# A change to a kernel

A Trainium2 kernel in raw Bass. Each change is traced through the code before it is run; then its result is given, and at the end why.

## The inputs

From the reference program:

~~~python
kernel_name = 'mk_seq_preln_d1_jaxref_r2_aa6592'
_drawn_inputs = setup_inputs
def setup_inputs(seed: int=0):
    np.random.seed(seed)
    _w = jnp.asarray
    def _L0_attn_setup():
        import jax, jax.numpy as jnp
        import numpy as np
        BATCH, SEQ, D_MODEL = (4, 1024, 512)
        D_STATE, D_CONV = (16, 4)
        def _silu(u):
            return u * jax.nn.sigmoid(u)
        key = jax.random.key(seed)
        ks = jax.random.split(key, 6)
        s = 0.02
        x = jax.random.normal(ks[0], (BATCH, SEQ, D_MODEL), jnp.float32)
        in_proj_w = jax.random.normal(ks[1], (2 * D_MODEL, D_MODEL), jnp.float32) * s
        conv_w = jax.random.normal(ks[2], (D_MODEL, D_CONV), jnp.float32) * s
        conv_b = jax.random.normal(ks[3], (D_MODEL,), jnp.float32) * s
        x_proj_w = jax.random.normal(ks[4], (2 * D_STATE + 1, D_MODEL), jnp.float32) * s
        A_log = jnp.log(jnp.broadcast_to(jnp.arange(1, D_STATE + 1, dtype=jnp.float32), (D_MODEL, D_STATE)))
        D_param = jnp.ones((D_MODEL,), jnp.float32)
        out_proj_w = jax.random.normal(ks[5], (D_MODEL, D_MODEL), jnp.float32) * s
        return {'x': x, 'in_proj_w': in_proj_w, 'conv_w': conv_w, 'conv_b': conv_b, 'x_proj_w': x_proj_w, 'A_log': A_log, 'D_param': D_param, 'out_proj_w': out_proj_w}
    _L0_attn_in = _L0_attn_setup()
    def _L0_ffn_setup():
        import jax, jax.numpy as jnp
        import numpy as np
        TOP_K = 2
        EPS = 1e-10
        key = jax.random.key(seed)
        k1, k2, k3, k4 = jax.random.split(key, 4)
        B, S, H, E = (4, 1024, 512, 8)
        tokens = jax.random.normal(k1, (B, S, H), dtype=jnp.float32)
        router_w = jax.random.normal(k2, (E, H), dtype=jnp.float32) * (1.0 / np.sqrt(H))
        router_b = jax.random.normal(k3, (E,), dtype=jnp.float32) * 0.01
        expert_weights = jax.random.normal(k4, (E, H, H), dtype=jnp.float32) * (1.0 / np.sqrt(H))
        return {'tokens': tokens, 'router_w': router_w, 'router_b': router_b, 'expert_weights': expert_weights}
    _L0_ffn_in = _L0_ffn_setup()
    _d = {'L0_attn_x': _L0_attn_in['x'], 'L0_attn_in_proj_w': _L0_attn_in['in_proj_w'], 'L0_attn_conv_w': _L0_attn_in['conv_w'], 'L0_attn_conv_b': _L0_attn_in['conv_b'], 'L0_attn_x_proj_w': _L0_attn_in['x_proj_w'], 'L0_attn_A_log': _L0_attn_in['A_log'], 'L0_attn_D_param': _L0_attn_in['D_param'], 'L0_attn_out_proj_w': _L0_attn_in['out_proj_w'], 'L0_ffn_router_w': _L0_ffn_in['router_w'], 'L0_ffn_router_b': _L0_ffn_in['router_b'], 'L0_ffn_expert_weights': _L0_ffn_in['expert_weights']}
    _x0 = _d['L0_attn_x']
    _d['L0_attn_x'] = jax.random.normal(jax.random.fold_in(jax.random.key(seed), 1), (8, 1024, 512), dtype=_x0.dtype)
    del _x0
    return _d
def setup_inputs(seed=0):
    import zlib
    import numpy as np
    out = dict(_drawn_inputs(seed))
    spreads = {'L0_attn_D_param': (1.0, 0.6)}
    factors = {'L0_attn_in_proj_w': 2.886,
     'L0_attn_conv_w': 3.533,
     'L0_attn_conv_b': 3.38,
     'L0_attn_x_proj_w': 8.0,
     'L0_attn_A_log': 8.0,
     'L0_attn_out_proj_w': 2.727}
    for name, (base, spread) in spreads.items():
        noise = np.random.default_rng([zlib.crc32(name.encode()), seed]).standard_normal(out[name].shape)
        drawn = base * np.exp(spread * noise) if base else spread * noise
        out[name] = jnp.asarray(drawn.astype(out[name].dtype))
    for name, factor in factors.items():
        out[name] = (out[name] * factor).astype(out[name].dtype)
    return out
~~~

## The kernel

This version passes the check below. Parts that the changes do not touch are left out, as marked.

~~~python
import concourse.bass as bass
from concourse import mybir
from contextlib import ExitStack
def mamba_moe_kernel(nc, x, in_w, conv_w, conv_b, xp_w, a_log, d_param, out_w,
                     router_w, router_b, expert_w, out):
    fp32 = mybir.dt.float32
    u32 = mybir.dt.uint32
    i32 = mybir.dt.int32
    AX = mybir.AxisListType
    ALU = mybir.AluOpType
    ACT = mybir.ActivationFunctionType
    P = 128
    TOKENS, D = x.shape
    SEQ = 1024
    T = 512
    Q = T // P
    C = D // P
    N = a_log.shape[1]
    TAPS = conv_w.shape[1]
    E = expert_w.shape[0]
    BLOCKS = TOKENS // T
    BATCHES = TOKENS // SEQ
    LN_EPS = 1e-5
    EPS = 1e-10
    ROWS = 2
    UR = 4
    M = 2 * C
    TOP = 2
    SQ = SEQ // P
    CAP = SEQ
    XT = TOP * SQ + E
    HALF_XT = XT // 2
    REGION = E * CAP
    RESULTS = XT * P
    prep = {n: [] for n in range(N)}
    post = {n: [] for n in range(N)}
    prep[3] += [("load_x", 0), ("load_x", 1)]
    prep[5] += [("norm_stat", 0), ("norm_rstd", 0), ("norm_stat", 1), ("norm_rstd", 1),
                ("norm_apply", 0), ("norm_apply", 1), ("norm_T", 0), ("norm_T", 1), ("load_x", 2), ("load_x", 3),
                ("norm_evict", 0), ("norm_evict", 1)]
    prep[6] += [("norm_stat", 2), ("norm_rstd", 2), ("norm_stat", 3), ("norm_rstd", 3),
                ("norm_apply", 2), ("norm_apply", 3), ("norm_T", 2), ("norm_T", 3),
                ("norm_evict", 2), ("norm_evict", 3), ("conv_edge", 0)]
    for m, (n, later) in enumerate([(6, 7), (7, 7), (7, 8), (8, 8), (8, 9), (9, 10), (9, 10), (10, 11)]):
        prep[n].append(("project", m))
        prep[later].append(("project_evict", m))
        if m < C:
            prep[later].append(("conv", m))
    prep[11] += [("silu", 0)]
    prep[12] += [("dt_project", 0), ("b_project", 0)]
    prep[13] += [("dt_exp", 0), ("dt_plus", 0), ("b_scale", 0), ("b_store", 0),
                 ("c_project", 0), ("c_project", 1)]
    prep[14] += [("c_evict", 0), ("c_evict", 1)]
    post[0] += [("load_res", 0), ("load_res", 1),
                ("y_T", 0), ("y_T", 1), ("y_skip", 0), ("y_skip", 1), ("y_T", 2), ("y_T", 3),
                ("y_gate", 0), ("y_gate", 1), ("y_skip", 2), ("y_skip", 3), ("y_gate", 2), ("y_gate", 3)]
    route = [[("residual", q), ("rstd2", q), ("norm2", q), ("norm2_T", q), ("norm2_evict", q), ("router", q),
              ("gate_logits", q), ("gate_exp", q), ("gate_top", q), ("gate_weights", q), ("rank", q),
              ("row_of", q), ("scatter", q)] for q in range(Q)]
    post[1] += [("out_project", 0)] + route[0][:2] + [("store_x1", 0), ("out_project", 1)] + route[0][2:5]
    post[2] += route[1][:2] + [("store_x1", 1), ("load_res", 2)] + route[0][5:10] + route[0][10:]
    post[3] += [("out_project", 2)] + route[1][2:6] + [("load_res", 3)] + route[2][:2] + [("store_x1", 2)] + route[1][6:10]
    post[4] += route[1][10:] + [("out_project", 3)] + route[2][2:6] + route[3][:2] + [("store_x1", 3)]
    post[5] += route[2][6:]
    post[6] += route[3][2:8]
    post[7] += route[3][8:]
    xpert = {n: [] for n in range(N)}
    where = [0, 0, 3, 6, 7, 8, 9, 11, 12, 13, 14, 15]
    assert len(where) == HALF_XT and not XT % 2
    for i, n in enumerate(where):
        if i == 0:
            xpert[n] += [("rows_load", 0), ("rows_T", 0), ("rows_evict", 0), ("rows_load", 1)]
        if i + 1 < HALF_XT:
            xpert[n] += [("rows_T", i + 1), ("rows_evict", i + 1)]
        if i + 2 < HALF_XT:
            xpert[n] += [("rows_load", i + 2)]
        xpert[n] += [("expert", i), ("expert_evict", i), ("rows_store", i)]
    comb = {n: [] for n in range(N)}
    for q in range(Q):
        comb[3 * q + 1] += [("fetch", q), ("gather", q, 0)]
        comb[3 * q + 2] += [("add_row", q, 0), ("gather", q, 1)]
        comb[3 * q + 3] += [("add_row", q, 1), ("store", q)]
    def spread(lists, parts):
        n = len(lists)
        return [lists[n * i // parts:n * (i + 1) // parts] for i in range(parts)]
    def iteration(j, half):
        def on(first, last):
            return not isinstance(j, int) or first <= j <= last
        scan, tail = on(0, BLOCKS - 1), on(1, BLOCKS)
        do_prep, do_post = on(-1, BLOCKS - 2), on(1, BLOCKS)
        do_xpert, do_comb = on(3, BLOCKS + 2), on(5, BLOCKS + 4)
        steps = []
        if half == 1 and on(3, BLOCKS + 3):
            steps += [("slots_age", 0)]
        if half == 1 and on(1, BLOCKS + 1):
            steps += [("new_sequence", 0)]
        for n in range(N):
            side = [x for x, do in ((comb[n], do_comb), (post[n], do_post), (prep[n], do_prep), (xpert[n], do_xpert)) if do]
            side = [spread(x, C) for x in side]
            m, blk = (N - 1, -1) if n == 0 else (n - 1, 0)
            summing = tail if n == 0 else scan
            if summing:
                steps += [("h_T", m, 0, blk), ("h_T", m, 1, blk)]
            if scan and n + 1 < N:
                steps.append(("load_b", n + 1, 0))
            elif do_prep and n + 1 == N:
                steps.append(("load_b", 0, 1))
            for c in range(C):
                if scan:
                    steps += [("decay", n, c), ("u", n, c), ("scan", n, c)]
                if summing:
                    steps.append(("h_sum", m, c, blk))
                    if c + 2 < Q:
                        steps.append(("h_T", m, c + 2, blk))
                if n:
                    for x in side:
                        steps += x[c]
            if n == 0:
                for x in side:
                    steps += sum(x, [])
            if scan:
                steps.append(("keep_h", n))
        return steps
    WORK = 4
    TAKES = {"norm_T": "norm_evict", "project": "project_evict", "dt_project": "dt_plus", "b_project": "b_scale",
             "c_project": "c_evict", "y_T": "y_skip", "out_project": "residual", "norm2_T": "norm2_evict",
             "router": "gate_logits", "rank": "row_of", "rows_T": "rows_evict", "expert": "expert_evict"}
    LOOP_FROM = 7
    def takes(j):
        out, freed = [], set()
        for s in iteration(j, j % 2):
            if s[0] in TAKES:
                if len(out) >= WORK:
                    old = out[-WORK]
                    assert (TAKES[old[0]], old[1]) in freed, (s, old)
                out.append(s)
            freed.add(s[:2])
        return {s: k for k, s in enumerate(out)}
    ORDINAL = {j: takes(j) for j in range(-1, max(BLOCKS + 5, LOOP_FROM + 2))}
    FIRST_USE = {j: sum(len(ORDINAL[i]) for i in range(-1, j)) for j in ORDINAL}
    LOOP_USES = len(ORDINAL[LOOP_FROM]) if BLOCKS > LOOP_FROM + 1 else WORK
    assert LOOP_USES % WORK == 0
    def use_of(j, half, key):
        if isinstance(j, int):
            k = FIRST_USE[j] + ORDINAL[j][key]
            return k % WORK, k // WORK
        at = LOOP_FROM if half == 1 else LOOP_FROM + 1
        k = FIRST_USE[at] + ORDINAL[at][key]
        return k % WORK, (j - at) * (LOOP_USES // WORK) + k // WORK
    ctx = ExitStack()
    with ctx:
        def sb(name, shape, dt=fp32):
            return ctx.enter_context(nc.sbuf_tensor(name, shape, dt))
        def sem(name):
            return ctx.enter_context(nc.semaphore(name))
# ... lines 156 to 164 left out
        neg_a = sb("neg_a", [P, C, N])
        ident = sb("ident", [P, P])
        earlier = sb("earlier", [P, P])
        ones = sb("ones", [P, P])
        lane = sb("lane", [P, E])
        tile_no = sb("tile_no", [1, XT])
        minus_half = sb("minus_half", [P, 1])
# ... lines 172 to 191 left out
        x1 = sb("x1", [P, 2, D])
        stat2 = sb("stat2", [P, Q, 6])
        mv2 = sb("mv2", [P, Q, 2])
        veps2 = sb("veps2", [P, Q])
        rstd2 = sb("rstd2", [P, Q])
        xn2 = sb("xn2", [P, D])
        xn2T = sb("xn2T", [P, C, P])
        logit = sb("logit", [P, E])
        top_logit = sb("top_logit", [P, 8])
# ... lines 201 to 207 left out
        pick = sb("pick", [P, SQ, TOP, E])
        mask = sb("mask", [P, E])
        mask_sum = sb("mask_sum", [P, E])
# ... lines 211 to 220 left out
        tiles_f = sb("tiles_f", [P, E])
        tiles_to = sb("tiles_to", [P, E])
        shift = sb("shift", [P, E])
        token_shift = sb("token_shift", [P, SQ, TOP, E])
        result_f = sb("result_f", [P, SQ, TOP])
        past = sb("past", [1, XT, E])
        expert_f = sb("expert_f", [1, XT])
        before_f = sb("before_f", [1, XT])
        row_f = sb("row_f", [1, XT])
# ... lines 230 to 233 left out
        ye = sb("ye", [P, D])
        x_out = sb("x_out", [P, D])
        y_row = sb("y_row", [P, D])
        def bank(name):
            return ctx.enter_context(nc.psum_tensor(name, [P, 512], fp32))
        decay_bank = [bank(f"decay{i}") for i in range(2)]
        hT_bank = [bank(f"hT{i}") for i in range(2)]
        work_bank = [bank(f"work{i}") for i in range(WORK)]
        b_dram = nc.dram_tensor("b_scratch", [2, N, T], fp32, kind="Internal").ap()
        x1_dram = nc.dram_tensor("x1_scratch", [TOKENS, D], fp32, kind="Internal").ap()
        row_dram = nc.dram_tensor("row_scratch", [2 * REGION, D], fp32, kind="Internal").ap()
        res_dram = nc.dram_tensor("result_scratch", [2 * RESULTS, D], fp32, kind="Internal").ap()
# ... lines 246 to 272 left out
        summed = sem("summed")
        y_gated = sem("y_gated")
        res_loaded = [sem(f"res_loaded{i}") for i in range(2)]
        x1_stored = [sem(f"x1_stored{i}") for i in range(2)]
        stat2_half = sem("stat2_half")
        stat2_ready = sem("stat2_ready")
        veps2_ready = sem("veps2_ready")
        rstd2_ready = sem("rstd2_ready")
        xn2_ready = sem("xn2_ready")
# ... lines 282 to 289 left out
        row_step = sem("row_step")
        row_summed = sem("row_summed")
        rows_ready = sem("rows_ready")
        scattered = sem("scattered")
        aged = sem("aged")
        flipped = sem("flipped")
        table_step = sem("table_step")
# ... lines 297 to 302 left out
        GATE_STEPS, WEIGHT_STEPS, TABLE_STEPS, AGE_STEPS = 5, 9, 19, 3
        WEIGHT_LOADS = 9
        ZERO_LOADS = 9
        def wait(eng, s, value):
            if not isinstance(value, int) or value > 0:
                eng.wait_ge(s, value)
        def hold(eng, s, value):
            wait(eng, s, value)
            eng.nop(nofuse=True)
        def wait_full(eng, j, half, key):
            bank_no, before = use_of(j, half, key)
            eng.wait_ge(work_full[bank_no], before + 1)
            return work_bank[bank_no], work_free[bank_no]
        def wait_product(eng, j, half, key, ps=None):
            bank_no, before = use_of(j, half, key)
            if work_bank[bank_no] is not ps:
                eng.wait_ge(work_full[bank_no], before + 1)
        def wait_used(eng, j, half, key, ps=None):
            bank_no, before = use_of(j, half, key)
            if work_bank[bank_no] is not ps:
                eng.wait_ge(work_free[bank_no], before + 1)
        def run(eng, steps_of):
            looped = max(BLOCKS - LOOP_FROM - 1, 0) // 2
            for j in range(-1, LOOP_FROM):
                steps_of(j, j % 2, j // 2, iteration(j, j % 2))
            if looped:
                with eng.Fori(0, looped) as b:
                    odd, even = 2 * b + LOOP_FROM, 2 * b + LOOP_FROM + 1
                    steps_of(odd, 1, b + LOOP_FROM // 2, iteration(odd, 1))
                    steps_of(even, 0, b + LOOP_FROM // 2 + 1, iteration(even, 0))
            for j in range(LOOP_FROM + 2 * looped, BLOCKS + 5):
                steps_of(j, j % 2, j // 2, iteration(j, j % 2))
        block = ctx.enter_context(nc.Block())
        @block.sync
        def _(sync):
# ... lines 338 to 346 left out
            def steps_of(j, half, pair, steps):
                p, r = j + 1, j - 1
                for s in steps:
                    if s[0] == "load_x":
# ... lines 351 to 354 left out
                        elif not isinstance(j, int) or j >= 0:
                            bank_no, before = use_of(j - 1, 1 - half, ("norm_T", q + 2))
                            hold(sync, work_full[bank_no], before + 1)
                        sync.dma_start(xn[:, q % 2, :], x[bass.ds(p * T + q * P, P), :]).then_inc(x_loaded[q % 2], 16)
                    elif s[0] == "load_res":
                        q = s[1]
                        hold(sync, x1_stored[q % 2], 16 * (2 * r + q // 2))
                        if q >= 2:
                            hold(sync, xn2_ready, r * Q + q - 1)
                        sync.dma_start(x1[:, q % 2, :], x[bass.ds(r * T + q * P, P), :]).then_inc(res_loaded[q % 2], 16)
                    elif s[0] == "store_x1":
                        q = s[1]
                        bank_no, before = use_of(j, half, ("out_project", q))
                        hold(sync, work_free[bank_no], before + 1)
                        sync.dma_start(x1_dram[bass.ds(r * T + q * P, P), :], x1[:, q % 2, :]).then_inc(x1_stored[q % 2], 16)
                    elif s[0] == "b_store":
                        bank_no, before = use_of(j, half, ("b_project", 0))
                        hold(sync, work_free[bank_no], before + 1)
                        sync.dma_start(b_dram[1 - half].rearrange("n (a b) -> n a b", a=2), b_rows).then_inc(b_stored, 16)
                    elif s[0] == "load_b":
                        n, of = s[1], j + s[2]
                        hold(sync, b_stored, 16 * (of + 1))
                        hold(sync, u_ready, (of * N + n - ROWS + 1) * C)
                        sync.dma_start(b_ring[:, n % ROWS, :], b_dram[(half + s[2]) % 2, n:n + 1, :].to_broadcast([P, T])).then_inc(b_loaded[n % ROWS], 16)
                    elif s[0] == "rows_load":
                        i = s[1]
                        if i == 0:
                            hold(sync, table_step, (pair - 1 + half) * TABLE_STEPS)
                            hold(sync, scattered, 16 * TOP * SQ * (pair - 1 + half))
                            if isinstance(j, int) and j == 3:
                                sync.wait_ge(rows_zeroed, 16 * ZERO_LOADS)
                        if i == 0 and (not isinstance(j, int) or j > 3):
# ... lines 387 to 392 left out
                        row = sync.value_load(tile_row[0:1, at:at + 1], min_val=0, max_val=2 * REGION - P)
                        sync.dma_start(xe[:], row_dram[bass.ds(row, P), :]).then_inc(rows_loaded, 16)
                    elif s[0] == "rows_store":
                        i = s[1]
# ... lines 397 to 417 left out
        def _(pool):
# ... lines 419 to 440 left out
            def steps_of(j, half, pair, steps):
                p, r = j + 1, j - 1
                for s in steps:
# ... lines 444 to 489 left out
                        def link(ins):
                            count[0] += 1
                            ins.then_inc(weight_step, 1)
                            hold(pool, weight_step, tile * WEIGHT_STEPS + count[0])
# ... lines 494 to 510 left out
                    elif s[0] == "scatter":
# ... lines 512 to 516 left out
                        if isinstance(j, int) and j == 1 and q == 0:
                            pool.wait_ge(rows_zeroed, 16 * ZERO_LOADS)
                        for k in range(TOP):
                            nc.gpsimd.indirect_dma_start(row_dram[:, :], bass.IndirectOffsetOnAxis(ap=row_at[:, at, k:k + 1], axis=0),
                                                         xn2[:], None).then_inc(scattered, 16)
                    elif s[0] == "gather":
                        q, k = s[1], s[2]
                        at = q + (1 - half) * Q
                        if q == 0 and k == 0:
                            hold(pool, rows_stored, 16 * XT * (pair - 2 + half))
                            if half == 1:
                                hold(pool, aged, (pair - 1 + half) * AGE_STEPS)
                        hold(pool, row_added, TOP * ((j - 5) * Q + q) + k)
                        nc.gpsimd.indirect_dma_start(y_row[:], None, res_dram[:, :],
                                                     bass.IndirectOffsetOnAxis(ap=rows_of[1][:, at, k:k + 1], axis=0)).then_inc(gathered, 16)
            run(pool, steps_of)
        @block.scalar
# ... lines 534 to 618 left out
        def _(dve):
# ... lines 620 to 622 left out
            def steps_of(j, half, pair, steps):
                p, r = j + 1, j - 1
                for s in steps:
# ... lines 626 to 696 left out
                    elif s[0] == "y_skip":
                        q = s[1]
                        ps, free = wait_full(dve, j, half, ("y_T", q))
                        if q == 0:
# ... lines 701 to 703 left out
                            else:
                                wait_product(dve, j - 1, 1 - half, ("out_project", Q - 1), ps)
                        nc.vector.tensor_tensor(out=y2[:, :, q * P:(q + 1) * P], in0=ps[:].rearrange("p (k t) -> p k t", k=C),
                                                in1=xc[:, 1 - half, :, q * P:(q + 1) * P], op=ALU.add).then_inc(free, 1)
                    elif s[0] == "residual":
                        q = s[1]
                        ps, free = wait_full(dve, j, half, ("out_project", q))
                        dve.wait_ge(res_loaded[q % 2], 16 * (2 * r + q // 2 + 1))
                        nc.vector.tensor_tensor(out=x1[:, q % 2, :], in0=ps[:], in1=x1[:, q % 2, :], op=ALU.add).then_inc(free, 1)
                        wait_used(dve, j, half, ("out_project", q))
                        nc.vector.bn_stats(out=stat2[:, q, :], in_=x1[:, q % 2, :]).then_inc(stat2_half, 1)
                        hold(dve, stat2_half, r * Q + q + 1)
                        nc.vector.bn_aggr(out=mv2[:, q, :], in_=stat2[:, q, :]).then_inc(stat2_ready, 1)
                    elif s[0] == "norm2":
                        q = s[1]
                        dve.wait_ge(rstd2_ready, r * Q + q + 1)
                        dve.wait_ge(stat2_ready, r * Q + q + 1)
                        wait(dve, scattered, 16 * TOP * (r * Q + q))
                        if q:
                            wait_product(dve, j, half, ("norm2_T", q - 1))
                        nc.vector.tensor_scalar(xn2[:], x1[:, q % 2, :], mv2[:, q, 0:1], rstd2[:, q:q + 1], ALU.subtract, ALU.mult).then_inc(xn2_ready, 1)
                    elif s[0] == "gate_logits":
                        q = s[1]
                        ps, free = wait_full(dve, j, half, ("router", q))
                        nc.vector.tensor_tensor(out=logit[:], in0=ps[:, 0:E], in1=b_router[:], op=ALU.add).then_inc(free, 1)
                        bank_no, before = use_of(j, half, ("router", q))
                        hold(dve, work_free[bank_no], before + 1)
                        base = (r * Q + q) * GATE_STEPS
                        nc.vector.max(top_logit[:], logit[:]).then_inc(gate_step, 1)
                        dve.wait_ge(gate_step, base + 1)
                        nc.vector.tensor_scalar(neg_top[:], top_logit[:, 0:1], -1.0, None, ALU.mult).then_inc(logits_ready, 1)
                    elif s[0] == "gate_top":
                        q = s[1]
# ... lines 737 to 777 left out
                    elif s[0] == "new_sequence":
                        if not isinstance(j, int) or j >= 3:
                            base = (pair - 1) * TABLE_STEPS
                            count = [0]
                            def link(ins):
                                count[0] += 1
                                ins.then_inc(table_step, 1)
                                dve.wait_ge(table_step, base + count[0])
                            dve.wait_ge(fill_ready, pair)
                            link(nc.vector.tensor_scalar(tiles_i[:], fill[:], 7, None, ALU.arith_shift_right))
                            link(nc.vector.tensor_copy(tiles_f[:], tiles_i[:]))
                            link(nc.vector.tensor_tensor_scan(out=tiles_to[:], data0=ones[:, 0:E], data1=tiles_f[:], initial=0.0,
                                                              op0=ALU.mult, op1=ALU.add))
                            link(nc.vector.tensor_tensor(out=shift[:], in0=tiles_to[:], in1=tiles_f[:], op=ALU.subtract))
                            link(nc.vector.scalar_tensor_tensor(out=shift[:], in0=shift[:], scalar=float(P), in1=row_base[:, 0:E],
                                                                op0=ALU.mult, op1=ALU.subtract))
                            link(nc.vector.tensor_tensor(out=token_shift[:], in0=pick[:],
                                                         in1=shift[:].rearrange("p (a b e) -> p a b e", a=1, b=1).to_broadcast([P, SQ, TOP, E]), op=ALU.mult))
                            link(nc.vector.tensor_reduce(result_f[:], token_shift[:], AX.X, ALU.add))
                            link(nc.vector.scalar_tensor_tensor(out=result_f[:], in0=result_f[:], scalar=row_base[:, E:E + 1], in1=row_f32[:],
                                                                op0=ALU.add, op1=ALU.add))
                            link(nc.vector.tensor_copy(rows_of[0][:], result_f[:]))
                            if not isinstance(j, int) or j > 3:
                                dve.wait_ge(rows_stored, 16 * HALF_XT * (j - 3))
                            link(nc.vector.tensor_tensor(out=past[:], in0=tiles_to[0:1, :].rearrange("p (a e) -> p a e", a=1).to_broadcast([1, XT, E]),
                                                         in1=tile_no[:].rearrange("p (i a) -> p i a", a=1).to_broadcast([1, XT, E]), op=ALU.is_le))
                            link(nc.vector.tensor_reduce(expert_f[:], past[:], AX.X, ALU.add))
                            link(nc.vector.tensor_tensor(out=past[:], in0=past[:],
                                                         in1=tiles_f[0:1, :].rearrange("p (a e) -> p a e", a=1).to_broadcast([1, XT, E]), op=ALU.mult))
                            link(nc.vector.tensor_reduce(before_f[:], past[:], AX.X, ALU.add))
                            link(nc.vector.scalar_tensor_tensor(out=row_f[:], in0=expert_f[:], scalar=float(CAP // P), in1=before_f[:],
                                                                op0=ALU.mult, op1=ALU.subtract))
                            link(nc.vector.tensor_tensor(out=row_f[:], in0=row_f[:], in1=tile_no[:], op=ALU.add))
                            link(nc.vector.tensor_scalar(row_f[:], row_f[:], float(REGION // P - 1), None, ALU.min))
                            link(nc.vector.tensor_scalar(tile_row[:], row_f[:], float(P), row_base[0:1, 0:1], ALU.mult, ALU.add))
                            link(nc.vector.tensor_scalar(tile_expert[:], expert_f[:], float(E - 1), None, ALU.min))
                            nc.vector.tensor_copy(tiles_i[:], fill[:]).then_inc(table_step, 1)
                            dve.wait_ge(table_step, base + TABLE_STEPS)
                            assert count[0] == TABLE_STEPS - 1, count[0]
                        if not isinstance(j, int) or j < BLOCKS:
                            wait(dve, rows_ready, (j - 1) * Q)
                            nc.vector.tensor_tensor(out=row_base[:], in0=row_flip[:], in1=row_base[:], op=ALU.subtract).then_inc(flipped, 1)
                    elif s[0] == "add_row":
                        q, k = s[1], s[2]
# ... lines 822 to 832 left out
        def _(pe):
            pe.wait_ge(const_step, 13)
            pe.wait_ge(weights_loaded, 16 * WEIGHT_LOADS)
            def take(j, half, key):
                bank_no, before = use_of(j, half, key)
                wait(pe, work_free[bank_no], before)
                return work_bank[bank_no], work_full[bank_no]
            def product(ps, left, right):
                for k in range(C):
                    last = nc.tensor.matmul(ps, left(k), right(k), start=(k == 0), stop=(k == C - 1))
                return last
            def transposes(ps, tile):
                for k in range(C):
                    last = nc.tensor.transpose(ps[:, k * P:(k + 1) * P], tile(k), ident[:])
                return last
            def steps_of(j, half, pair, steps):
                p, r = j + 1, j - 1
                for s in steps:
# ... lines 851 to 877 left out
                    elif s[0] == "c_project":
                        ps, full = take(j, half, s)
                        for i in range(2):
                            q = 2 * s[1] + i
                            last = product(ps[:, i * N:(i + 1) * N], lambda k: xc[:, 1 - half, k, q * P:(q + 1) * P],
                                           lambda k: w_xp[:, k, N:2 * N])
                        last.then_inc(full, 1)
                    elif s[0] == "y_T":
                        q = s[1]
                        ps, full = take(j, half, s)
                        pe.wait_ge(summed, (r * N + N - 1) * Q + q + 1)
                        transposes(ps[:], lambda k: acc[:, q, k * P:(k + 1) * P]).then_inc(full, 1)
                    elif s[0] == "out_project":
                        q = s[1]
                        ps, full = take(j, half, s)
                        pe.wait_ge(y_gated, r * Q + q + 1)
                        product(ps[:], lambda k: y2[:, k, q * P:(q + 1) * P], lambda k: w_out[:, k, :]).then_inc(full, 1)
                    elif s[0] == "norm2_T":
                        q = s[1]
                        ps, full = take(j, half, s)
                        pe.wait_ge(xn2_ready, r * Q + q + 1)
                        transposes(ps[:], lambda k: xn2[:, k * P:(k + 1) * P]).then_inc(full, 1)
                    elif s[0] == "router":
                        q = s[1]
                        ps, full = take(j, half, s)
                        wait_used(pe, j, half, ("norm2_T", q), ps)
                        product(ps[:, 0:E], lambda k: xn2T[:, k, :], lambda k: w_router[:, k, :]).then_inc(full, 1)
                    elif s[0] == "rank":
                        q = s[1]
                        at = q + (1 - half) * Q
                        ps, full = take(j, half, s)
                        pe.wait_ge(mask_ready, r * Q + q + 1)
                        nc.tensor.matmul(ps[:, 0:E], earlier[:], mask[:], start=True, stop=(at == 0))
                        if at:
                            nc.tensor.matmul(ps[:, 0:E], ones[:], mask_sum[:], start=False, stop=True)
                        last = nc.tensor.matmul(ps[:, E:2 * E], ones[:], mask[:], start=True, stop=(at == 0))
                        if at:
                            last = nc.tensor.matmul(ps[:, E:2 * E], ones[:], mask_sum[:], start=False, stop=True)
                        last.then_inc(full, 1)
                    elif s[0] == "rows_T":
                        i = s[1]
                        ps, full = take(j, half, s)
                        pe.wait_ge(rows_loaded, 16 * ((j - 3) * HALF_XT + i + 1))
                        transposes(ps[:], lambda k: xe[:, k * P:(k + 1) * P]).then_inc(full, 1)
                    elif s[0] == "expert":
                        i = s[1]
# ... lines 924 to 929 left out
                        ps, full = take(j, half, s)
                        wait_used(pe, j, half, ("rows_T", i), ps)
                        product(ps[:], lambda k: xeT[:, i % 2, k, :],
                                lambda k: w_exp[:, bass.ds(expert, 1), k * D:(k + 1) * D].rearrange("p a n -> p (a n)")).then_inc(full, 1)
            run(pe, steps_of)
_INS = ['x', 'in_w', 'conv_w', 'conv_b', 'xp_w', 'a_log', 'd_param', 'out_w', 'router_w', 'router_b', 'expert_w']
def kernel(**inputs):
# ... lines 937 to 957 left out
    for name in _INS:
        v = _np.ascontiguousarray(given[name])
        arrays[f"in_{name}"] = v
        args.append(nc.dram_tensor(f"in_{name}", v.shape, _mybir.dt.from_np(v.dtype), kind="ExternalInput").ap())
    out = nc.dram_tensor("out", given['x'].shape, _mybir.dt.from_np(given['x'].dtype), kind="ExternalOutput").ap()
# ... lines 963 to 966 left out
~~~

## The check

Each version is built for the chip and then run in the instruction-level simulator with its race detector on. The run must end, and the outputs must be finite and agree with the reference within bounds. A version can fail by a data race, a semaphore race, a deadlock, NaN or inf, wrong values, a read of memory that it has not written, or a refusal by the build. The simulator fills memory that was never written with NaN and refuses most reads of bytes that still belong to an earlier tile. The race detector takes semaphore waits and drains, with what follows from them, as order. Queue order serves between TensorE's matmuls and transposes, except in the row-tile case below; on another engine it does not order a compute instruction's write after an earlier compute instruction's read, whatever the distance. It also counts as data races, when nothing orders them, two engines on one PSUM bank and 32-partition quadrant, reads included; two matmuls from different row tiles of one tiling mode into one bank and quadrant; and two Pool instructions in which different Q7 cores both read or both write the same 16 partitions, the cores being counted from each operand's start partition. A wait on an engine's compute instruction covers its earlier compute instructions. Most reads of SBUF or PSUM bytes last written under another tensor's name are refused, padding included.

## Change 1, to the kernel above

~~~diff
--- before.py
+++ after.py
@@ -32,71 +32,52 @@
     HALF_XT = XT // 2
     REGION = E * CAP
     RESULTS = XT * P
-    prep = {n: [] for n in range(N)}
-    post = {n: [] for n in range(N)}
-    prep[3] += [("load_x", 0), ("load_x", 1)]
-    prep[5] += [("norm_stat", 0), ("norm_rstd", 0), ("norm_stat", 1), ("norm_rstd", 1),
-                ("norm_apply", 0), ("norm_apply", 1), ("norm_T", 0), ("norm_T", 1), ("load_x", 2), ("load_x", 3),
-                ("norm_evict", 0), ("norm_evict", 1)]
-    prep[6] += [("norm_stat", 2), ("norm_rstd", 2), ("norm_stat", 3), ("norm_rstd", 3),
-                ("norm_apply", 2), ("norm_apply", 3), ("norm_T", 2), ("norm_T", 3),
-                ("norm_evict", 2), ("norm_evict", 3), ("conv_edge", 0)]
-    for m, (n, later) in enumerate([(6, 7), (7, 7), (7, 8), (8, 8), (8, 9), (9, 10), (9, 10), (10, 11)]):
-        prep[n].append(("project", m))
-        prep[later].append(("project_evict", m))
+    prep, post, experts, comb = [], [], [], []
+    for q in range(Q):
+        at = [18, 20, 26, 28][q]
+        prep += [([8, 9, 19, 21][q], ("load_x", q)), (at - 4, ("norm_stat", q)), (at - 4, ("norm_rstd", q)),
+                 (at - 2, ("norm_apply", q)), (at, ("norm_T", q)), (at + 1, ("norm_evict", q))]
+    prep += [(29, ("conv_edge", 0))]
+    for m in range(M):
+        at = 30 + 2 * m
+        prep += [(at, ("project", m)), (at + 2, ("project_evict", m))]
         if m < C:
-            prep[later].append(("conv", m))
-    prep[11] += [("silu", 0)]
-    prep[12] += [("dt_project", 0), ("b_project", 0)]
-    prep[13] += [("dt_exp", 0), ("dt_plus", 0), ("b_scale", 0), ("b_store", 0),
-                 ("c_project", 0), ("c_project", 1)]
-    prep[14] += [("c_evict", 0), ("c_evict", 1)]
-    post[0] += [("load_res", 0), ("load_res", 1),
-                ("y_T", 0), ("y_T", 1), ("y_skip", 0), ("y_skip", 1), ("y_T", 2), ("y_T", 3),
-                ("y_gate", 0), ("y_gate", 1), ("y_skip", 2), ("y_skip", 3), ("y_gate", 2), ("y_gate", 3)]
-    route = [[("residual", q), ("rstd2", q), ("norm2", q), ("norm2_T", q), ("norm2_evict", q), ("router", q),
-              ("gate_logits", q), ("gate_exp", q), ("gate_top", q), ("gate_weights", q), ("rank", q),
-              ("row_of", q), ("scatter", q)] for q in range(Q)]
-    post[1] += [("out_project", 0)] + route[0][:2] + [("store_x1", 0), ("out_project", 1)] + route[0][2:5]
-    post[2] += route[1][:2] + [("store_x1", 1), ("load_res", 2)] + route[0][5:10] + route[0][10:]
-    post[3] += [("out_project", 2)] + route[1][2:6] + [("load_res", 3)] + route[2][:2] + [("store_x1", 2)] + route[1][6:10]
-    post[4] += route[1][10:] + [("out_project", 3)] + route[2][2:6] + route[3][:2] + [("store_x1", 3)]
-    post[5] += route[2][6:]
-    post[6] += route[3][2:8]
-    post[7] += route[3][8:]
-    xpert = {n: [] for n in range(N)}
-    where = [0, 0, 3, 6, 7, 8, 9, 11, 12, 13, 14, 15]
-    assert len(where) == HALF_XT and not XT % 2
-    for i, n in enumerate(where):
-        if i == 0:
-            xpert[n] += [("rows_load", 0), ("rows_T", 0), ("rows_evict", 0), ("rows_load", 1)]
+            prep += [(at + 3, ("conv", m))]
+    prep += [(46, ("silu", 0)), (48, ("dt_project", 0)), (50, ("b_project", 0)), (50, ("dt_exp", 0)), (52, ("dt_plus", 0)),
+             (53, ("b_scale", 0)), (54, ("b_store", 0)), (55, ("c_project", 0)), (56, ("c_project", 1)),
+             (57, ("c_evict", 0)), (58, ("c_evict", 1))]
+    for q in range(Q):
+        at = [4, 7, 12, 16][q]
+        post += [(q, ("y_T", q)), (q + 1, ("y_skip", q)), (q + 2, ("y_gate", q)), ([0, 0, 9, 12][q], ("load_res", q)),
+                 (at, ("out_project", q)), (at + 2, ("residual", q)), (at + 2, ("rstd2", q)), (at + 3, ("store_x1", q))]
+        at = [10, 23, 36, 49][q]
+        post += [(at, ("load_x1", q)), (at + 2, ("norm2", q)), (at + 3, ("norm2_T", q)), (at + 4, ("norm2_evict", q)),
+                 (at + 5, ("router", q)), (at + 6, ("gate_logits", q)), (at + 7, ("gate_exp", q)), (at + 8, ("gate_top", q)),
+                 (at + 9, ("gate_weights", q)), (at + 11, ("rank", q)), (at + 12, ("row_of", q)), (at + 13, ("scatter", q))]
+    experts += [(7, ("rows_load", 0)), (9, ("rows_T", 0)), (9, ("rows_load", 1)), (10, ("rows_evict", 0))]
+    for i, at in enumerate([11, 14, 19, 22, 25, 28, 47, 53, 55, 57, 60, 62]):
         if i + 1 < HALF_XT:
-            xpert[n] += [("rows_T", i + 1), ("rows_evict", i + 1)]
+            experts += [(at, ("rows_T", i + 1)), (at + 1, ("rows_evict", i + 1))]
         if i + 2 < HALF_XT:
-            xpert[n] += [("rows_load", i + 2)]
-        xpert[n] += [("expert", i), ("expert_evict", i), ("rows_store", i)]
-    comb = {n: [] for n in range(N)}
+            experts += [(at, ("rows_load", i + 2))]
+        experts += [(at, ("expert", i)), (min(at + 2, N * C - 1), ("expert_evict", i)), (min(at + 3, N * C - 1), ("rows_store", i))]
     for q in range(Q):
-        comb[3 * q + 1] += [("fetch", q), ("gather", q, 0)]
-        comb[3 * q + 2] += [("add_row", q, 0), ("gather", q, 1)]
-        comb[3 * q + 3] += [("add_row", q, 1), ("store", q)]
-    def spread(lists, parts):
-        n = len(lists)
-        return [lists[n * i // parts:n * (i + 1) // parts] for i in range(parts)]
+        at = [8, 21, 34, 47][q]
+        comb += [(at, ("fetch", q)), (at, ("gather", q, 0)), (at + 3, ("add_row", q, 0)), (at + 4, ("gather", q, 1)),
+                 (at + 7, ("add_row", q, 1)), (at + 8, ("store", q))]
     def iteration(j, half):
         def on(first, last):
             return not isinstance(j, int) or first <= j <= last
         scan, tail = on(0, BLOCKS - 1), on(1, BLOCKS)
         do_prep, do_post = on(-1, BLOCKS - 2), on(1, BLOCKS)
-        do_xpert, do_comb = on(3, BLOCKS + 2), on(5, BLOCKS + 4)
+        side = sum([x for x, do in ((comb, on(5, BLOCKS + 4)), (post, do_post), (prep, do_prep),
+                                    (experts, on(3, BLOCKS + 2))) if do], [])
+        if half == 1:
+            side = [(6, ("slots_age", 0))] * on(3, BLOCKS + 3) + [(6, ("new_sequence", 0))] * on(1, BLOCKS + 1) + side
+        place = {at: [s for a, s in side if a == at] for at in range(N * C)}
+        assert sum(len(x) for x in place.values()) == len(side)
         steps = []
-        if half == 1 and on(3, BLOCKS + 3):
-            steps += [("slots_age", 0)]
-        if half == 1 and on(1, BLOCKS + 1):
-            steps += [("new_sequence", 0)]
         for n in range(N):
-            side = [x for x, do in ((comb[n], do_comb), (post[n], do_post), (prep[n], do_prep), (xpert[n], do_xpert)) if do]
-            side = [spread(x, C) for x in side]
             m, blk = (N - 1, -1) if n == 0 else (n - 1, 0)
             summing = tail if n == 0 else scan
             if summing:
@@ -112,12 +93,7 @@
                     steps.append(("h_sum", m, c, blk))
                     if c + 2 < Q:
                         steps.append(("h_T", m, c + 2, blk))
-                if n:
-                    for x in side:
-                        steps += x[c]
-            if n == 0:
-                for x in side:
-                    steps += sum(x, [])
+                steps += place[n * C + c]
             if scan:
                 steps.append(("keep_h", n))
         return steps
@@ -165,7 +141,7 @@
         neg_a = sb("neg_a", [P, C, N])
         ident = sb("ident", [P, P])
         earlier = sb("earlier", [P, P])
-        ones = sb("ones", [P, P])
+        ones = sb("ones", [P, E])
         lane = sb("lane", [P, E])
         tile_no = sb("tile_no", [1, XT])
         minus_half = sb("minus_half", [P, 1])
@@ -194,7 +170,7 @@
         mv2 = sb("mv2", [P, Q, 2])
         veps2 = sb("veps2", [P, Q])
         rstd2 = sb("rstd2", [P, Q])
-        xn2 = sb("xn2", [P, D])
+        xn2 = sb("xn2", [P, 2, D])
         xn2T = sb("xn2T", [P, C, P])
         logit = sb("logit", [P, E])
         top_logit = sb("top_logit", [P, 8])
@@ -221,9 +197,7 @@
         tiles_f = sb("tiles_f", [P, E])
         tiles_to = sb("tiles_to", [P, E])
         shift = sb("shift", [P, E])
-        token_shift = sb("token_shift", [P, SQ, TOP, E])
         result_f = sb("result_f", [P, SQ, TOP])
-        past = sb("past", [1, XT, E])
         expert_f = sb("expert_f", [1, XT])
         before_f = sb("before_f", [1, XT])
         row_f = sb("row_f", [1, XT])
@@ -234,6 +208,8 @@
         ye = sb("ye", [P, D])
         x_out = sb("x_out", [P, D])
         y_row = sb("y_row", [P, D])
+        token_shift = y_row[:, 0:SQ * TOP * E].rearrange("p (t k e) -> p t k e", t=SQ, k=TOP)
+        past = y_row[0:1, SQ * TOP * E:SQ * TOP * E + XT * E].rearrange("p (i e) -> p i e", i=XT)
         def bank(name):
             return ctx.enter_context(nc.psum_tensor(name, [P, 512], fp32))
         decay_bank = [bank(f"decay{i}") for i in range(2)]
@@ -273,6 +249,7 @@
         summed = sem("summed")
         y_gated = sem("y_gated")
         res_loaded = [sem(f"res_loaded{i}") for i in range(2)]
+        x1_loaded = [sem(f"x1_loaded{i}") for i in range(2)]
         x1_stored = [sem(f"x1_stored{i}") for i in range(2)]
         stat2_half = sem("stat2_half")
         stat2_ready = sem("stat2_ready")
@@ -290,7 +267,7 @@
         row_step = sem("row_step")
         row_summed = sem("row_summed")
         rows_ready = sem("rows_ready")
-        scattered = sem("scattered")
+        scattered = [sem(f"scattered{i}") for i in range(2)]
         aged = sem("aged")
         flipped = sem("flipped")
         table_step = sem("table_step")
@@ -359,14 +336,18 @@
                     elif s[0] == "load_res":
                         q = s[1]
                         hold(sync, x1_stored[q % 2], 16 * (2 * r + q // 2))
-                        if q >= 2:
-                            hold(sync, xn2_ready, r * Q + q - 1)
                         sync.dma_start(x1[:, q % 2, :], x[bass.ds(r * T + q * P, P), :]).then_inc(res_loaded[q % 2], 16)
                     elif s[0] == "store_x1":
                         q = s[1]
                         bank_no, before = use_of(j, half, ("out_project", q))
                         hold(sync, work_free[bank_no], before + 1)
                         sync.dma_start(x1_dram[bass.ds(r * T + q * P, P), :], x1[:, q % 2, :]).then_inc(x1_stored[q % 2], 16)
+                    elif s[0] == "load_x1":
+                        q = s[1]
+                        hold(sync, x1_stored[q % 2], 16 * (2 * r + q // 2 + 1))
+                        if q >= 2 or not isinstance(j, int) or j > 1:
+                            hold(sync, scattered[q % 2], 16 * TOP * (2 * r + q // 2))
+                        sync.dma_start(xn2[:, q % 2, :], x1_dram[bass.ds(r * T + q * P, P), :]).then_inc(x1_loaded[q % 2], 16)
                     elif s[0] == "b_store":
                         bank_no, before = use_of(j, half, ("b_project", 0))
                         hold(sync, work_free[bank_no], before + 1)
@@ -380,7 +361,8 @@
                         i = s[1]
                         if i == 0:
                             hold(sync, table_step, (pair - 1 + half) * TABLE_STEPS)
-                            hold(sync, scattered, 16 * TOP * SQ * (pair - 1 + half))
+                            for i2 in range(2):
+                                hold(sync, scattered[i2], 16 * TOP * SQ // 2 * (pair - 1 + half))
                             if isinstance(j, int) and j == 3:
                                 sync.wait_ge(rows_zeroed, 16 * ZERO_LOADS)
                         if i == 0 and (not isinstance(j, int) or j > 3):
@@ -518,14 +500,16 @@
                             pool.wait_ge(rows_zeroed, 16 * ZERO_LOADS)
                         for k in range(TOP):
                             nc.gpsimd.indirect_dma_start(row_dram[:, :], bass.IndirectOffsetOnAxis(ap=row_at[:, at, k:k + 1], axis=0),
-                                                         xn2[:], None).then_inc(scattered, 16)
+                                                         xn2[:, q % 2, :], None).then_inc(scattered[q % 2], 16)
                     elif s[0] == "gather":
                         q, k = s[1], s[2]
                         at = q + (1 - half) * Q
                         if q == 0 and k == 0:
                             hold(pool, rows_stored, 16 * XT * (pair - 2 + half))
                             if half == 1:
-                                hold(pool, aged, (pair - 1 + half) * AGE_STEPS)
+                                hold(pool, aged, pair * AGE_STEPS)
+                                if not isinstance(j, int) or j <= BLOCKS + 1:
+                                    hold(pool, table_step, pair * TABLE_STEPS)
                         hold(pool, row_added, TOP * ((j - 5) * Q + q) + k)
                         nc.gpsimd.indirect_dma_start(y_row[:], None, res_dram[:, :],
                                                      bass.IndirectOffsetOnAxis(ap=rows_of[1][:, at, k:k + 1], axis=0)).then_inc(gathered, 16)
@@ -718,10 +702,8 @@
                         q = s[1]
                         dve.wait_ge(rstd2_ready, r * Q + q + 1)
                         dve.wait_ge(stat2_ready, r * Q + q + 1)
-                        wait(dve, scattered, 16 * TOP * (r * Q + q))
-                        if q:
-                            wait_product(dve, j, half, ("norm2_T", q - 1))
-                        nc.vector.tensor_scalar(xn2[:], x1[:, q % 2, :], mv2[:, q, 0:1], rstd2[:, q:q + 1], ALU.subtract, ALU.mult).then_inc(xn2_ready, 1)
+                        dve.wait_ge(x1_loaded[q % 2], 16 * (2 * r + q // 2 + 1))
+                        nc.vector.tensor_scalar(xn2[:, q % 2, :], xn2[:, q % 2, :], mv2[:, q, 0:1], rstd2[:, q:q + 1], ALU.subtract, ALU.mult).then_inc(xn2_ready, 1)
                     elif s[0] == "gate_logits":
                         q = s[1]
                         ps, free = wait_full(dve, j, half, ("router", q))
@@ -791,20 +773,20 @@
                             link(nc.vector.tensor_tensor(out=shift[:], in0=tiles_to[:], in1=tiles_f[:], op=ALU.subtract))
                             link(nc.vector.scalar_tensor_tensor(out=shift[:], in0=shift[:], scalar=float(P), in1=row_base[:, 0:E],
                                                                 op0=ALU.mult, op1=ALU.subtract))
-                            link(nc.vector.tensor_tensor(out=token_shift[:], in0=pick[:],
+                            link(nc.vector.tensor_tensor(out=token_shift, in0=pick[:],
                                                          in1=shift[:].rearrange("p (a b e) -> p a b e", a=1, b=1).to_broadcast([P, SQ, TOP, E]), op=ALU.mult))
-                            link(nc.vector.tensor_reduce(result_f[:], token_shift[:], AX.X, ALU.add))
+                            link(nc.vector.tensor_reduce(result_f[:], token_shift, AX.X, ALU.add))
                             link(nc.vector.scalar_tensor_tensor(out=result_f[:], in0=result_f[:], scalar=row_base[:, E:E + 1], in1=row_f32[:],
                                                                 op0=ALU.add, op1=ALU.add))
                             link(nc.vector.tensor_copy(rows_of[0][:], result_f[:]))
                             if not isinstance(j, int) or j > 3:
                                 dve.wait_ge(rows_stored, 16 * HALF_XT * (j - 3))
-                            link(nc.vector.tensor_tensor(out=past[:], in0=tiles_to[0:1, :].rearrange("p (a e) -> p a e", a=1).to_broadcast([1, XT, E]),
+                            link(nc.vector.tensor_tensor(out=past, in0=tiles_to[0:1, :].rearrange("p (a e) -> p a e", a=1).to_broadcast([1, XT, E]),
                                                          in1=tile_no[:].rearrange("p (i a) -> p i a", a=1).to_broadcast([1, XT, E]), op=ALU.is_le))
-                            link(nc.vector.tensor_reduce(expert_f[:], past[:], AX.X, ALU.add))
-                            link(nc.vector.tensor_tensor(out=past[:], in0=past[:],
+                            link(nc.vector.tensor_reduce(expert_f[:], past, AX.X, ALU.add))
+                            link(nc.vector.tensor_tensor(out=past, in0=past,
                                                          in1=tiles_f[0:1, :].rearrange("p (a e) -> p a e", a=1).to_broadcast([1, XT, E]), op=ALU.mult))
-                            link(nc.vector.tensor_reduce(before_f[:], past[:], AX.X, ALU.add))
+                            link(nc.vector.tensor_reduce(before_f[:], past, AX.X, ALU.add))
                             link(nc.vector.scalar_tensor_tensor(out=row_f[:], in0=expert_f[:], scalar=float(CAP // P), in1=before_f[:],
                                                                 op0=ALU.mult, op1=ALU.subtract))
                             link(nc.vector.tensor_tensor(out=row_f[:], in0=row_f[:], in1=tile_no[:], op=ALU.add))
@@ -896,7 +878,7 @@
                         q = s[1]
                         ps, full = take(j, half, s)
                         pe.wait_ge(xn2_ready, r * Q + q + 1)
-                        transposes(ps[:], lambda k: xn2[:, k * P:(k + 1) * P]).then_inc(full, 1)
+                        transposes(ps[:], lambda k: xn2[:, q % 2, k * P:(k + 1) * P]).then_inc(full, 1)
                     elif s[0] == "router":
                         q = s[1]
                         ps, full = take(j, half, s)
@@ -909,10 +891,10 @@
                         pe.wait_ge(mask_ready, r * Q + q + 1)
                         nc.tensor.matmul(ps[:, 0:E], earlier[:], mask[:], start=True, stop=(at == 0))
                         if at:
-                            nc.tensor.matmul(ps[:, 0:E], ones[:], mask_sum[:], start=False, stop=True)
-                        last = nc.tensor.matmul(ps[:, E:2 * E], ones[:], mask[:], start=True, stop=(at == 0))
+                            nc.tensor.matmul(ps[:, 0:E], ones[:, 0:1].to_broadcast([P, P]), mask_sum[:], start=False, stop=True)
+                        last = nc.tensor.matmul(ps[:, E:2 * E], ones[:, 0:1].to_broadcast([P, P]), mask[:], start=True, stop=(at == 0))
                         if at:
-                            last = nc.tensor.matmul(ps[:, E:2 * E], ones[:], mask_sum[:], start=False, stop=True)
+                            last = nc.tensor.matmul(ps[:, E:2 * E], ones[:, 0:1].to_broadcast([P, P]), mask_sum[:], start=False, stop=True)
                         last.then_inc(full, 1)
                     elif s[0] == "rows_T":
                         i = s[1]
~~~

### Trace

1. Hunks in order.
- The schedule becomes a list of 64 slots, `place[n * C + c]`. It moves most side steps, and `slots_age` and `new_sequence` go to slot 6.
- `ones` shrinks to [P, E]. `xn2` becomes [P, 2, D].
- `token_shift` and `past` become views of `y_row`.
- New semaphores `x1_loaded[2]`; `scattered` becomes two.
- `load_res` loses its `xn2_ready` hold. New step `load_x1` fills `xn2` from `x1_dram`.
- `rows_load` waits on both `scattered`. The scatter reads `xn2[:, q % 2]`. The gather gains a `table_step` hold.
- `norm2` works in place on `xn2` and loses two waits. The table code uses the views. PE reads `xn2[:, q % 2]` and a broadcast of `ones`.

2. Sizes: TOKENS 8192, BLOCKS 16, Q = C = 4, N = 16, XT 24. SBUF per partition: `ones` -480, `xn2` +2048, `token_shift` -512, `past` -768, net +288 bytes. The growth is small and the total cannot be formed.

3. Does the build assertion in `takes` trip? With all groups on, the takes are y_T0..3 (slots 0-3), out0 (4), out1 (7), rows_T0 (9), rows_T1 and expert0 (11), out2 (12), norm2_T0 (13), rows_T2 and expert1 (14), router0 (15), out3 (16), norm_T0 (18). Expert0 follows out0 by four, freed by residual at 6. Router0 follows out2, freed at 14. Out3 follows norm2_T0, freed at 14. The tight places come late. Expert7 (53) needs `dt_plus` (52). Router3 (54) needs `b_scale` (53). Expert8 (55) needs evict of 7, also slot 55 but earlier in the list. Rows_T10 (57) needs `c_evict` 0 at 57, and prep precedes experts. Expert11 (62) needs evict of 9 (59). The middle was stepped the same way: rank1 (34) needs rows_T6, evicted at 29; dt (48) needs project7, evicted at 46. All hold. The count is 60, divisible by 4, so `LOOP_USES` is accepted.

4. Views of `y_row`: `token_shift` takes columns 0-127 and `past` 128-319 on partition 0, within 512. Does the DVE write collide with the last `add_row` read? That step is at slot 54 of j-1. The write comes after several `dve.wait_ge(table_step, ...)` on later DVE instructions, which cover the read. Does the next gather collide with the table reads? At j = 5, pair 2, the gather holds `table_step` 38, the value after the second table. At j = 17 it holds 152, reached in `new_sequence` of j = 17. At j = 19 no table runs and the guard drops the hold. Ordered both ways.

5. `scattered` split: per block each parity gets 2 scatters of two DMAs, +64. `rows_load` holds 16*2*8//2 = 128 per sequence of two blocks on each, which is right. `load_x1` for r = 0, q = 2 holds 16*2*1 = 32, scatter 0 complete. For r = 1, q = 0 it holds 64. That hold also covers the old PE read: scatter follows `row_of`, which needs rank, later on PE than `norm2_T`. The wait removed from `norm2` is thereby replaced.

6. Deadlock on the sync queue? `load_x1` sits at slots 10, 23, 36, 49. It needs stores at 7, 10, 15, 19 and scatters two tiles back: q = 2 at 36 needs scatter 0 (23), q = 3 at 49 needs scatter 1 (36). Next block, q = 1 at 23 needs scatter 3 (62 of the block before). Every need lies earlier, so no cycle shows.

7. `x1_loaded`: norm2 waits 16*(2r + q//2 + 1), one DMA of that parity at a time, since the next load awaits the scatter. The bytes of `xn2` are written before norm2 under that name. `load_x1` holds the store count 16*(2r + q//2 + 1), so the DRAM read is ordered after the write.

8. `ones[:, 0:1].to_broadcast([P, P])` is a stationary operand with column step 0, all ones as before. Its dim 0 still steps partitions. The Trainium skill allows weight column steps around zero for fast loads and forbids none here. The constant set-up that may use `ones` is left out.

9. The wait removed from `load_res`. Who reads `x1[:, q % 2, :]`? The residual step issues `tensor_tensor(... in1=x1 ...).then_inc(free, 1)`, then `bn_stats(out=stat2[:, q, :], in_=x1[:, q % 2, :]).then_inc(stat2_half, 1)`. `store_x1` also reads it. Formerly norm2 read it too, and `hold(sync, xn2_ready, r * Q + q - 1)` put norm2 of q-2, with the earlier `bn_stats`, before the reload. Norm2 no longer reads `x1`, but `bn_stats` still does.

10. What now orders `bn_stats(0)` before `load_res(2)`? The remaining hold is `x1_stored[0]` at 16*(2r+1). The store behind it held `work_free[bank] >= before + 1`, raised by the `tensor_tensor`, which precedes `bn_stats`. A wait covers the signalled compute instruction and its engine's earlier compute instructions, not the later `bn_stats`. The chain therefore stops short of the read.

11. Could another sync wait close it? Residual 0 is at slot 6, store 0 at 7, `load_res` 2 at 9. With scan on, `load_b(3)` at the start of n = 2 holds `u_ready` at (16j+2)*4, through slot 7. If `u` runs on DVE that covers `bn_stats`; the line naming its engine is left out. At j = 16, `scan = on(0, 15)` is false and prep is off, so there is neither `load_b` nor `load_x`. What remains before slot 9 on sync is `load_res` 0 and 1, `rows_load` 0 (7) with `table_step` 7*19 and `scattered` for finished blocks, `store_x1` 0, and possibly `fetch` 0 (8). The `rows_load` 0 lines on reuse of `xe`, and fetch, are partly left out. Their natural subjects belong to earlier iterations. `rows_load` 1 at slot 9 comes after `load_res` 2, as post precedes experts. `add_row` is only at slot 11.

12. So at j = 16, r = 15, the DMA writes `x1[:, 0, :]` while nothing printed orders the DVE read by `bn_stats` of q = 0. The DMA store between them makes an actual overlap unlikely, but elapsed time is not order. For q = 3, residual 1 is at 9, store 1 at 10, `load_res` 3 at 12. `load_x1` 0 at 10 holds only store and scatter counts. `rows_load` 2 at 11 may wait on PE work in lines left out, so this pair is less certain.

13. `mv2` and `rstd2` live until norm2 3 at slot 51 and are rewritten from slot 6 of the next block, behind the `stat2_half` wait on DVE. `new_sequence` at slot 6 precedes `rows_load` 0 at 7 and the first `row_of` at 22, so the flip of `row_base` keeps its place.

14. Ranking: the assertion, aliasing, counts and queue cycles close. The open fault is the reload of `x1` against `bn_stats`, plainest in the tail block where no `load_b` stands between. The values would probably come out right. The forecast is a data race report on `x1`, short of an unseen sync wait that orders it.

Verdict before the run: it fails with a data race (chance of passing: 30 in 100).

### Result

The version failed with a data race.

~~~text
RaceCondition: Single-core race (core 0)
WRITE(x1) without proper synchronization with prior op READ(x1) which is DVE instruction #4014, but this WRITE is only synchronized with DVE instructions through #4013. The current op is SDMA packets on HWDGE queue of SP (qSPDynamicHW) engines 0,1,2,3,4,5,6,7,8,9,10,11,12,13,14,15 (#931 on engine 0).
Prior Instruction I-20922 : DVE BNStats wait:S[work_free0]>=219 out=[dt.float32@stat2_set:[[24, 128], [1, 6]]] in=[dt.float32@x1_set:[[1024, 128], [1, 512]]]  update:S[stat2_half]++1
Current Instruction I-3843 :  SP DMACopy out=[dt.float32@x1_set:[[1024, 128], [1, 512]]] in=[dt.float32@in_x_set+4063232:[[512, 128], [1, 512]]] queue=qSPDynamicHW mode=Copy oob_is_err=True cce_op=AluOpType.bypass single_packet=False ant_dge_precooked=True  update:S[res_loaded0]+=16
~~~

## Trying a fix

Steps 9 to 12 found it. The source of the unsynchronized SP write of `x1` starts at 4063232 = 7936 * 512, so it is `load_res` q = 2 at r = 15. DVE #4014 is `BNStats`, one past the covered #4013; a `stat2_half` hold must cover it.

~~~diff
--- before.py
+++ after.py
@@ -337,4 +337,5 @@
                         q = s[1]
                         hold(sync, x1_stored[q % 2], 16 * (2 * r + q // 2))
+                        hold(sync, stat2_half, r * Q + q - 1)
                         sync.dma_start(x1[:, q % 2, :], x[bass.ds(r * T + q * P, P), :]).then_inc(res_loaded[q % 2], 16)
                     elif s[0] == "store_x1":
~~~

The `bn_stats` two tiles back raises `stat2_half` to `r * Q + q - 1`, across blocks too, so all four reloads follow their reader; the `x1_stored` hold still covers the store. At r = 0 the counts -1 and 0 skip the wait. The needed residuals sit at slots 6 and 9, before reloads at 9 and 12, so no cycle arises. The main risk is another lost order in the tail iterations, where `load_b` is absent. Chance of passing: 84 in 100.

The patched version passed the check.

The run confirms that the `stat2_half` hold removes the reported race and that the check finds no other fault behind it; the patched version was not run on a chip. The patch cures the fault. It gives up the overlap of a reload with the `bn_stats` read. "The needed residuals sit at slots 6 and 9" holds for q = 2 and 3; for q = 0 and 1 they are at 14 and 18 of the block before. No run tested the hold for q < 2 or q = 3 alone.

## Why change 1 failed

The check's rule decides: a wait on an engine's compute instruction covers that instruction and its earlier compute instructions, never a later one. Before the change, `hold(sync, xn2_ready, r * Q + q - 1)` ordered the reloads of q = 2 and 3 after this read, since `norm2` of the tile two back follows its `bn_stats` on DVE. That earlier blocks were still covered after the change, by the `u_ready` hold of `load_b`, is likely.

On a chip the ordering is equally absent, but a whole DMA store must complete between the add and the reload. The Trainium skill, in its DMA page, puts the fixed DMA cost near 2 µs, so harm looks improbable and is unsettled (not run).

The trace in hindsight. The forecast of the trace was right. Steps 9 to 11 decided it, and they hold: `bn_stats` comes after the increment that the store waits for, and j = 16 lacks `load_b`. Step 11 left open the engine of `u` and the `rows_load` and fetch lines, and guessed at their "natural subjects"; the result settles that none of them ordered this read. The q = 3 pair of step 12 was not reported. In the patched version the same new hold covers it with 60 + 3 - 1 = 62, the count raised by `bn_stats` of tile 1. The patched version keeps the printed schedule, views, split `scattered` and broadcast `ones`, so the closures on those stand for the simulator.

To carry over. When a wait is removed because its named reader moved to another buffer, list every other reader that it covered, and check whether the remaining semaphore is raised before or after each one. Check also the tail iterations, where waits from other stages vanish.
